# A change to a kernel

A Trainium2 kernel in raw Bass. Each change is traced through the code before it is run; then its result is given, and at the end why.

## The inputs

From the reference program:

~~~python
kernel_name = 'mk_gnn_preln_d2_gnn_r8_747c07'
~~~

The reference program's inputs, by name, type and shape:

~~~text
x: float32 [12500, 64]
src: int32 [200000]
dst: int32 [200000]
edge_attr_64: float32 [200000, 64]
L0_gnn_W_l: float32 [64, 256]
L0_gnn_b_l: float32 [256]
L0_gnn_W_r: float32 [64, 256]
L0_gnn_b_r: float32 [256]
L0_gnn_W_e: float32 [64, 256]
L0_gnn_att: float32 [4, 64]
L0_gnn_bias: float32 [64]
L0_gnn_gamma: float32 [64]
L0_gnn_beta: float32 [64]
L1_gnn_w_l: float32 [64, 64]
L1_gnn_w_r: float32 [64, 64]
L1_gnn_b: float32 [64]
~~~

## The kernel

This version passes the check below. Parts that the changes do not touch are left out, as marked.

~~~python
import numpy as np
N, E, F, H = 12500, 200000, 64, 4
NB = 98
NP = NB * 128
NT = 1563
NS = 1664
G = 128
NIT = NS // G
NHALF = NS // 16
WC = 66
MC = H * WC
AC = 329
CH = NS * 128 // 32
BIGNEG = -1.0e30
def build(nc, x, src_t, dst_t, dfirst, ea, w_l, b_l, w_r, b_r, w_e, rep, bias, v_l, v_r, cst, trow, out):
    import concourse.bass as bass
    from concourse import mybir
    f32, bf16, i32 = mybir.dt.float32, mybir.dt.bfloat16, mybir.dt.int32
    ALU, ACT, AX = mybir.AluOpType, mybir.ActivationFunctionType, mybir.AxisListType
    ds = bass.ds
    V, A, P, Q, S = nc.vector, nc.scalar, nc.tensor, nc.gpsimd, nc.sync
    def sb(name, shape, dt=f32):
        return nc.alloc_sbuf_tensor(name, shape, dt).ap()
    def dram(name, shape, dt=f32):
        return nc.dram_tensor(name, shape, dt, kind="Internal").ap()
    BIG = sb("BIG", [128, 26000 + NS * 4])
    AL = sb("AL", [128, NS * 4])
    LM = BIG[:, 26000:26000 + NS * 4]
    X0, SCR = BIG[:, 13000:13000 + NB * F], BIG[:, 19300:19300 + NB * F]
    X = AL[:, 0:NB * F]
    C = sb("C", [128, 128 + 128 + 13 + 2])
    ident, iota, sidx, padm = C[:, 0:128], C[:, 128:256], C[:, 256:269], C[:, 269:270]
    pidx = C[:, 270:271]
    Wz = sb("Wz", [128, MC])
    Wzs = sb("Wzs", [128, MC])
    Wr = sb("Wr", [65, MC])
    Wb = sb("Wb", [1, 2, MC])
    a8 = sb("a8", [128, MC])
    REP = sb("REP", [128, 256 + 192])
    W2 = sb("W2", [128, F])
    Wl2 = sb("Wl2", [128, 2, F])
    Wb5 = sb("Wb5", [5, F])
    allone = sb("allone", [128, 128])
    ones = allone[0:1, :]
    zall = sb("zall", [128, 16, 2, F])
    zo = sb("zo", [128, 2, 256])
    tmp = sb("tmp", [128, MC])
    oh = sb("oh", [128, 4, 4, 128])
    mS = sb("mS", [128, 4, 16], i32)
    mR = sb("mR", [128, 4, 16])
    alq = sb("alq", [128, 2, 64])
    lmS = sb("lmS", [128, 4, 64])
    sm = sb("sm", [128, 17, NB])
    bT = sm.rearrange("p k b -> p (k b)")[0:1, 0:NS].bitcast(i32)
    sc2 = sb("sc2", [128, 3])
    rc = sb("rc", [128, NB])
    rb = sb("rb", [128, 12, AC])
    rbf_ = rb.rearrange("p s c -> p (s c)")
    rB = rbf_[:, 0:2048].bitcast(bf16).rearrange("p (h s e) -> p h s e", h=2, e=128)
    ohT = rbf_[:, 2048:3072].rearrange("p (q s n) -> p q s n", q=2, n=128)
    hw = rbf_[:, 0:2048].rearrange("p (g h f) -> p g h f", h=4, f=F)
    PS = nc.alloc_psum_tensor("PS", [128, 8, 512], f32).ap()
    hD = dram("hD", [NP, F])
    h2D = dram("h2D", [NP, F])
    keyD = dram("keyD", [1, NS * 128 + 2])
    metaS = dram("metaS", [NHALF + 2, 128, 16], i32)
    metaR = dram("metaR", [NHALF + 2, 128, 16])
    relD = dram("relD", [NHALF + 1, 16 * 128], bf16)
    tabD = dram("tabD", [2, NS], i32)
    zD = dram("zD", [NS // 4, 128, 8 * F])
    lmD = dram("lmD", [NHALF + 2, 128, 64])
    class Tick:
        def __init__(self, name):
            self.s, self.n = nc.alloc_semaphore(name), 0
        def on(self, ins, k=1):
            ins.then_inc(self.s, k)
            self.n += k
            return ins
        def wait(self, *engines):
            for e in engines:
                e.wait_ge(self.s, self.n)
    class Flow:
        def __init__(self, name):
            self.s, self.n, self.eng = nc.alloc_semaphore(name), 0, None
        def take(self, eng, k=1):
            assert self.eng in (None, eng)
            self.eng = eng
            self.n += k
            eng.wait_ge(self.s, self.n)
        def close(self):
            if self.n:
                self.eng.wait_ge(self.s, self.n).then_inc(self.s, -self.n)
            self.n, self.eng = 0, None
    def take1(eng, sem):
        eng.wait_ge(sem, 1).then_inc(sem, -1)
    def close(*flows):
        for f in flows:
            f.close()
    sv, sa, sp, sg = Tick("sv"), Tick("sa"), Tick("sp"), Tick("sg")
    nsem = [0]
    def dsem():
        nsem[0] += 1
        return Tick(f"d{nsem[0]}")
    def dma(eng, o, i, t):
        t.on(eng.dma_start(o, i), 16)
    def v(ins):
        sv.on(ins)
        sv.wait(V)
    def barrier():
        nc.all_engine_barrier()
    def bc(ap, shape):
        return ap.to_broadcast(shape)
    dW, dC, dX, dT = dsem(), dsem(), dsem(), dsem()
    X03, X3 = (t.rearrange("p (b f) -> p b f", f=F) for t in (X0, X))
    dma(S, X03, x.rearrange("(b p) f -> p b f", p=128), dX)
    dma(A, C, cst, dC)
    dF = LM[0:1, 4800:4800 + NT].bitcast(i32)
    dma(A, dF, dfirst, dT)
    TR = LM[0:1, 0:NT]
    dma(A, TR, trow, dT)
    def by_head(t, rows):
        return t[rows, :].rearrange("p (h c) -> p h c", c=WC)
    Wz4, Wr4 = by_head(Wz, slice(0, 128)), by_head(Wr, slice(0, 65))
    a84 = by_head(a8, slice(0, 128))
    Wb4 = Wb.rearrange("p t (h c) -> p t h c", c=WC)
    dma(S, REP, rep, dW)
    dma(S, Wz4[0:64, :, 0:F], w_l.rearrange("k (h f) -> k h f", f=F), dW)
    dma(S, Wz4[64:128, :, 0:F], w_e.rearrange("k (h f) -> k h f", f=F), dW)
    dma(S, Wr4[0:64, :, 0:F], w_r.rearrange("k (h f) -> k h f", f=F), dW)
    dma(S, Wb4[:, 0, :, 0:F], b_l.rearrange("(o h f) -> o h f", o=1, f=F), dW)
    dma(S, Wb4[:, 1, :, 0:F], b_r.rearrange("(o h f) -> o h f", o=1, f=F), dW)
    dma(S, W2[0:64, :], v_l, dW)
    dma(S, W2[64:128, :], v_r, dW)
    for h in range(H):
        dma(S, Wl2[(h % 2) * 64:(h % 2) * 64 + 64, h // 2, :], w_l[:, h * F:(h + 1) * F], dW)
    dma(S, Wb5[0:4, :], b_l.rearrange("(h f) -> h f", f=F), dW)
    dma(S, Wb5[4:5, :], bias.rearrange("(o f) -> o f", o=1), dW)
    sg.on(Q.memset(allone, 1.0))
    sg.on(Q.memset(a84[:, :, 64:65], 1.0))
    sg.on(Q.memset(a84[:, :, 65:66], -1.0))
    pad = zall[0:1, 0, 0, 0:1]
    sg.on(Q.memset(pad, -5.0))
    dK = dsem()
    sg.wait(S)
    dma(S, keyD[:, 0:1], pad, dK)
    dma(S, keyD[:, NS * 128 + 1:NS * 128 + 2], pad, dK)
    TB, CMP = BIG[:, 0:2048], BIG[:, 2048:2048 + NT]
    dT.wait(V)
    dC.wait(V, P)
    prow, fbi = LM[0:1, 1600:1600 + NT], LM[0:1, 3200:3200 + NT].bitcast(i32)
    v(V.tensor_scalar(fbi, dF, 7, None, ALU.arith_shift_right))
    v(V.tensor_copy(prow, fbi))
    v(V.tensor_tensor(prow, prow, TR, ALU.add))
    v(V.memset(prow[:, 0:1], 0.0))
    sv.wait(P)
    sg.wait(P)
    for c in range(4):
        w = min(512, NT - 512 * c)
        sp.on(P.matmul(PS[:, c, 0:w], ones, prow[:, 512 * c:512 * c + w], start=True, stop=True))
    sp.wait(A)
    for c in range(4):
        w = min(512, NT - 512 * c)
        sa.on(A.copy(TB[:, 512 * c:512 * c + w], PS[:, c, 0:w]))
    sa.wait(V)
    cnt, bst, b128, eoff, bcl = (sm[:, i, 0:13] for i in range(11, 16))
    for k in range(13):
        v(V.tensor_scalar(CMP, TB[:, 0:NT], sidx[:, k:k + 1], None, ALU.is_le))
        v(V.tensor_reduce(cnt[:, k:k + 1], CMP, AX.X, ALU.add))
    v(V.tensor_scalar(cnt, cnt, -1.0, None, ALU.add))
    v(V.tensor_tensor(bst, sidx, cnt, ALU.subtract))
    v(V.tensor_scalar(b128, bst, 128.0, None, ALU.mult))
    v(V.tensor_scalar(bcl, bst, float(NB - 1), None, ALU.min))
    v(V.tensor_scalar(eoff, cnt, 128.0, None, ALU.mult))
    tI = sb("tI", [128, 3, 13], i32)
    v(V.tensor_copy(tI[:, 0, :], cnt))
    v(V.tensor_copy(tI[:, 1, :], bcl))
    v(V.tensor_copy(tI[:, 2, :], eoff))
    sv.wait(Q, S)
    dG, dB = dsem(), dsem()
    dI = AL[:, 0:NS].bitcast(i32).rearrange("p (k e) -> p k e", e=128)
    sI = AL[:, NS:2 * NS].bitcast(i32).rearrange("p (k e) -> p k e", e=128)
    for k in range(13):
        for o, t in ((dI, dst_t), (sI, src_t)):
            dG.on(Q.indirect_dma_start(o[:, k, :], None, t,
                                       bass.IndirectOffsetOnAxis(tI[:, 0, k:k + 1], 0)), 16)
    with nc.allow_non_contiguous_dma(reason="two small tables, once"):
        for r in range(2):
            dma(S, tabD[r, :].rearrange("(k p) -> p k", p=128), tI[:, 1 + r, :], dB)
    dB.wait(S)
    dG.wait(V)
    REL = BIG[:, 0:NS].rearrange("p (k e) -> p k e", e=128)
    SF = BIG[:, NS:2 * NS]
    DF = BIG[:, 2 * NS:3 * NS].rearrange("p (k e) -> p k e", e=128)
    V1, V2 = BIG[:, 3 * NS:4 * NS], BIG[:, 4 * NS:5 * NS]
    v(V.tensor_copy(SF, AL[:, NS:2 * NS].bitcast(i32)))
    v(V.tensor_copy(BIG[:, 2 * NS:3 * NS], AL[:, 0:NS].bitcast(i32)))
    for k in range(13):
        sv.on(V.tensor_scalar(REL[:, k, :], DF[:, k, :], b128[:, k:k + 1], None, ALU.subtract))
    sv.wait(V, P)
    RELf, DFf = BIG[:, 0:NS], BIG[:, 2 * NS:3 * NS]
    RB = BIG[:, 7 * NS:7 * NS + NS // 2].bitcast(bf16)
    v(V.tensor_copy(RB, RELf))
    sv.wait(S)
    dM = dsem()
    dma(S, relD[0:NHALF].rearrange("(k a) (b e) -> (a b) k e", a=8, e=128), RB.rearrange("p (k e) -> p k e", e=128), dM)
    dma(S, relD[NHALF:NHALF + 1].rearrange("a (b e) -> (a b) e", e=128), RB[0:16, 0:128], dM)
    v(V.tensor_scalar(V1, RELf, 0.0, None, ALU.is_ge))
    v(V.scalar_tensor_tensor(V2, RELf, 127.0, V1, ALU.is_le, ALU.mult))
    v(V.scalar_tensor_tensor(V1, DFf, 1.0, V2, ALU.add, ALU.mult))
    v(V.tensor_scalar(V2, V1, -1.0, None, ALU.add))
    sv.wait(S)
    dma(S, keyD[:, 1:1 + NS * 128].rearrange("o (k p e) -> (o p) k e", p=128, e=128),
        V2.rearrange("p (k e) -> p k e", e=128), dK)
    MR, MS = BIG[:, 5 * NS:6 * NS], BIG[:, 6 * NS:7 * NS].bitcast(i32)
    for which, frm, to in ((0, RELf, MR), (1, SF, MS)):
        for k in range(13):
            bk = which * 4 + k // 4
            sp.on(P.transpose(PS[:, bk, (k % 4) * 128:(k % 4) * 128 + 128], frm[:, k * 128:k * 128 + 128], ident))
        sp.wait(V)
        for q in range(4):
            w = min(512, NS - 512 * q)
            sv.on(V.tensor_copy(to[:, 512 * q:512 * q + w], PS[:, which * 4 + q, 0:w]))
    sv.wait(S)
    MR3 = MR.rearrange("p (a c) -> p a c", c=16)
    dma(S, metaR[0:NHALF].rearrange("a p c -> p a c"), MR3, dM)
    dma(S, metaR[NHALF:NHALF + 2].rearrange("a p c -> p a c"), MR3[:, 0:2, :], dM)
    MS3 = MS.rearrange("p (a c) -> p a c", c=16)
    dma(S, metaS[0:NHALF].rearrange("a p c -> p a c"), MS3, dM)
    dma(S, metaS[NHALF:NHALF + 2].rearrange("a p c -> p a c"), MS3[:, 0:2, :], dM)
    dM.wait(S)
    dK.wait(S)
    dW.wait(V, P)
    sg.wait(V)
    lin = sm[:, 5, 0:4]
    prod = tmp[:, 0:256].rearrange("p (h f) -> p h f", f=F)
    attv = REP[:, 0:256].rearrange("p (h f) -> p h f", f=F)
    def extend(w4, n):
        v(V.tensor_tensor(prod[0:n], w4[:, :, 0:F], attv[0:n], ALU.mult))
        v(V.tensor_reduce(lin[0:n], prod[0:n], AX.X, ALU.add))
        v(V.tensor_scalar(w4[:, :, 64], lin[0:n], 0.2, None, ALU.mult))
        v(V.tensor_scalar(w4[:, :, 65], lin[0:n], -0.2, None, ALU.mult))
    v(V.tensor_scalar(a84[:, :, 0:F], attv, 0.8, None, ALU.mult))
    v(V.tensor_tensor(Wb4[:, 0, :, 0:F], Wb4[:, 0, :, 0:F], Wb4[:, 1, :, 0:F], ALU.add))
    extend(Wz4, 128)
    extend(Wr4[0:64], 64)
    extend(Wb4[:, 0, :, :], 1)
    v(V.tensor_copy(Wr[64:65, :], Wb[:, 0, :]))
    v(V.tensor_copy(Wzs, Wz))
    v(V.tensor_tensor(Wzs[0:64, :], Wzs[0:64, :], Wr[0:64, :], ALU.add))
    v(V.tensor_scalar(Wl2, Wl2, 0.25, None, ALU.mult))
    v(V.tensor_scalar(Wb5[0:4, :], Wb5[0:4, :], 0.25, None, ALU.mult))
    def layernorm_relu(xin, hout, s3, t0):
        mean, var, rstd = sm[:, t0, :], sm[:, t0 + 1, :], sm[:, t0 + 2, :]
        v(V.tensor_reduce(mean, xin, AX.X, ALU.add))
        v(V.tensor_scalar(mean, mean, 1.0 / F, None, ALU.mult))
        v(V.tensor_tensor(hout, xin, bc(mean.unsqueeze(2), [128, NB, F]), ALU.subtract))
        sv.wait(A)
        sa.on(A.activation(s3, hout, ACT.Square))
        sa.wait(V)
        v(V.tensor_reduce(var, s3, AX.X, ALU.add))
        v(V.tensor_scalar(var, var, 1.0 / F, 1e-5, ALU.mult, ALU.add))
        sv.wait(A)
        sa.on(A.activation(var, var, ACT.Sqrt))
        sa.wait(V)
        v(V.reciprocal(rstd, var))
        v(V.tensor_scalar(hout, hout, 0.0, None, ALU.max))
        v(V.tensor_tensor(hout, hout, bc(rstd.unsqueeze(2), [128, NB, F]), ALU.mult))
    dX.wait(V)
    H0 = AL[:, 0:NB * F]
    H03 = H0.rearrange("p (b f) -> p b f", f=F)
    layernorm_relu(X03, H03, SCR.rearrange("p (b f) -> p b f", f=F), 8)
    sv.wait(S, P)
    dH = dsem()
    dma(S, hD.rearrange("(b p) f -> p b f", p=128), H03, dH)
    barrier()
    hT = zo.rearrange("p t c -> p (t c)")[0:65, :].rearrange("p (t c) -> p t c", c=128)
    sv.on(V.memset(hT[64:65, :, :], 1.0))
    sv.wait(P)
    at = {}
    for b in range(NB + 1):
        if b < NB:
            if b >= 2:
                P.wait_ge(sa.s, at["copy", b - 2])
            sp.on(P.transpose(PS[0:64, b % 2, 0:128], H03[:, b, :], ident))
            if b >= 4:
                A.wait_ge(sp.s, at["mul", b - 4])
            sp.wait(A)
            sa.on(A.copy(hT[0:64, b % 4, :], PS[0:64, b % 2, 0:128]))
            at["copy", b] = sa.n
        if b >= 1:
            b -= 1
            P.wait_ge(sa.s, at["copy", b])
            if b >= 4:
                P.wait_ge(sv.s, at["out", b - 4])
            sp.on(P.matmul(PS[:, 2 + b % 4, 0:MC], hT[:, b % 4, :], Wr, start=True, stop=True))
            at["mul", b] = sp.n
            sp.wait(V)
            sv.on(V.tensor_copy(BIG[:, b * MC:(b + 1) * MC], PS[:, 2 + b % 4, 0:MC]))
            at["out", b] = sv.n
    sv.wait(S)
    dma(S, bT, tabD[0:1, :], dB)
    dB.wait(S, V, P)
    dH.wait(S, Q)
    barrier()
    def sems(name, n):
        return [nc.alloc_semaphore(f"{name}{i}") for i in range(n)]
    def flows(name, n):
        return [Flow(f"{name}{i}") for i in range(n)]
    NQ = G // 4
    hs = sems("hs", 8)
    assert [q.num for q in hs] == list(range(hs[0].num, hs[0].num + 8))
    es, st, ms, mr, mb, mf = flows("es", 4), flows("st", 4), flows("ms", 4), flows("mr", 4), flows("mb", 2), flows("mf", 2)
    gf, t_rdy, zo_rdy, oh_rdy, m_rdy, dv_done, go, fin = flows("p1_", 8)
    Q.inc_swdge_sem(hs, [64] * 8, mode="add")
    for q in st:
        S.sem_inc(q.s, 16)
    S.sem_inc(mf[1].s, 1)
    S.sem_inc(dv_done.s, 4)
    def load_src(row, slot):
        S.dma_start(mS[:, slot, :], metaS[row, :, :].rearrange("a p c -> (a p) c")).then_inc(ms[slot].s, 16)
    msf = Flow("msf")
    S.sem_inc(msf.s, 2)
    for half in range(2):
        load_src(ds(half, 1), half)
    barrier()
    def load_rel_turned(row, p):
        S.dma_start(rB[:, p, :, :].rearrange("p s e -> p (s e)"),
                    relD[row, :].rearrange("a c -> (a c)").partition_broadcast(128)).then_inc(mb[p].s, 16)
    class Table:
        def __init__(self, eng, tab, i, name, top):
            self.eng, self.tab, self.i, self.top = eng, tab, i, top
            self.regs = [eng.alloc_register(f"{name}{j}") for j in range(16)]
        def __call__(self, j):
            if j % 16 == 0:
                self.eng.load(self.regs, self.tab[0:1, ds(self.i * G + j, 16)])
            return self.eng.snap(self.regs[j % 16], min_val=0, max_val=self.top)
    def ahead(eng, ap):
        eng.lower_ap(ap)
        return ap
    def load_rel(row, slot):
        S.dma_start(mR[:, slot, :], metaR[row, :, :].rearrange("a p c -> (a p) c")).then_inc(mr[slot].s, 16)
    def onehots(q):
        if q % 4 == 0:
            mrv.take(V)
        k = q % 4
        return V.tensor_tensor(oh[:, q % 4, :, :], bc(iota.unsqueeze(1), [128, 4, 128]),
                               bc(mR[:, (q // 4) % 4, 4 * k:4 * k + 4].unsqueeze(2), [128, 4, 128]), ALU.is_equal)
    def onehot(eng, q, k):
        j = 4 * (q % 4) + k
        return eng.tensor_scalar(oh[:, q % 4, k, :], iota, mR[:, (q // 4) % 4, j:j + 1], None, ALU.is_equal)
    def onehots_turned(q):
        p = (q // 4) % 2
        if q % 4 == 0:
            mb[p].take(V, 16)
        k = q % 4
        return V.tensor_scalar(ohT[:, q % 2, :, :], rB[:, p, 4 * k:4 * k + 4, :], pidx, None, ALU.is_equal)
    load_rel_turned(ds(0, 1), 0)
    for q in range(2):
        onehots_turned(q).then_inc(oh_rdy.s, 1)
    close(mb[0])
    with nc.Fori(0, NIT) as i:
        et = Table(S, tabD[1:2, :], i, "e", NT * 128 - 128)
        for j in range(G):
            if j % 16 == 12:
# ... lines 365 to 373 left out
        for j in range(G):
# ... lines 375 to 379 left out
            if j % 4 == 0:
                gf.take(Q)
            Q.indirect_dma_start(zall[:, j % 16, 0, :], None, hD,
                                 bass.IndirectOffsetOnAxis(mS[:, (j // 16) % 4, j % 16:j % 16 + 1], 0)
                                 ).then_inc(hs[q % 8], 16)
        pt = Table(P, bT, i, "pb", NB - 1)
        def turn(p):
            for j in (2 * p, 2 * p + 1):
                if j % 16 == 0:
                    take1(P, go.s)
                if j % 4 == 0:
                    P.wait_ge(hs[(j // 4) % 8], 64)
                    es[(j // 4) % 4].take(P, 64)
                ins = P.transpose(PS[:, p % 2, (j % 2) * 128:(j % 2) * 128 + 128],
                                  zall[:, j % 16, :, :].rearrange("p t f -> p (t f)"), ident)
            ins.then_inc(t_rdy.s, 1)
        def products(j):
            xr = ahead(P, BIG[:, ds(pt(j) * MC, MC)])
            if j % 4 == 0:
                oh_rdy.take(P)
            dv_done.take(P)
            if j % 2 == 0:
                zo_rdy.take(P)
            m = PS[:, 2 + j % 4, 0:MC]
            P.matmul(m, zo[:, (j // 2) % 2, (j % 2) * 128:(j % 2) * 128 + 128], Wz, start=True, stop=False)
            P.matmul(m, ohT[:, (j // 4) % 2, j % 4, :], xr, start=False, stop=True).then_inc(m_rdy.s, 1)
        turn(0)
        for p in range(G // 2):
# ... lines 408 to 411 left out
        for p in range(G // 2):
            t_rdy.take(A)
            A.copy(zo[:, p % 2, :], PS[:, p % 2, 0:256]).then_inc(zo_rdy.s, 1)
            if p % 2 == 1:
                q = p // 2
# ... lines 417 to 419 left out
        def keep_alpha(half):
            V.tensor_copy(AL[:, ds(i * (4 * G) + 64 * half, 64)], alq[:, half % 2, :])
        for j in range(G):
            m_rdy.take(V)
# ... lines 424 to 429 left out
            for h in range(H):
                m = PS[:, 2 + j % 4, h * WC:(h + 1) * WC]
                k = V.scalar_tensor_tensor(m, m, 0.0, a84[:, h, :], ALU.max, ALU.mult,
                                           accum_out=alq[:, (j // 16) % 2, 4 * (j % 16) + h:4 * (j % 16) + h + 1])
            k.then_inc(dv_done.s, 1)
            if j % 16 == 15:
# ... lines 436 to 441 left out
    for q in st:
        S.wait_ge(q.s, 16)
    D, Fl, AT = BIG[:, 0:CH + 2], BIG[:, 6660:6660 + CH + 1], BIG[:, 13320:13320 + CH]
    dD = dsem()
    kf = keyD[0, :]
    for h in range(4):
# ... lines 448 to 452 left out
    def move(q, o, i):
        if q % 2:
            sa.on(A.copy(o, i))
        else:
            sv.on(V.tensor_copy(o, i))
# ... lines 458 to 472 left out
    B = D[:, 0:CH]
# ... lines 474 to 477 left out
        def d(ap):
            return ap[:, ::-1] if backwards else ap
# ... lines 480 to 504 left out
    FWD = LM
# ... lines 506 to 517 left out
    for q in range(26):
        frm, to = (AT, AL4) if q < 13 else (B, LM4)
# ... lines 520 to 524 left out
        for r in range(4):
            c = 4 * k + r
            sp.on(P.transpose(PS[:, q % 4, r * 128:r * 128 + 128], frm[:, c * 128:c * 128 + 128], ident))
        sp.wait(A if q % 2 else V)
        move(q, to[:, 4 * k:4 * k + 4, :, :], PS[:, q % 4, :].rearrange("p (c j h) -> p c j h", c=4, h=4))
        marks.append((sv.n, sa.n))
    sv.wait(S)
    sa.wait(S)
    dL = dsem()
    LM3 = LM.rearrange("p (a c) -> p a c", c=64)
    dma(S, lmD[0:NHALF].rearrange("a p c -> p a c"), LM3, dL)
    dma(S, lmD[NHALF:NHALF + 2].rearrange("a p c -> p a c"), LM3[:, 0:2, :], dL)
# ... lines 537 to 539 left out
    sa.wait(V)
    sg.on(Q.memset(rb[:, :, 264:265], 1.0))
    sg.on(Q.memset(BIG[:, 16000:26000], 0.0))
    sg.wait(P)
    v(V.memset(BIG[:, 0:16000], 0.0))
    dL.wait(V, S)
    v(V.memset(BIG[:, 26000:32300], 0.0))
    hb = zall.rearrange("p (q s) t f -> p q s t f", s=4)
    hq, ml = flows("hq", 4), flows("ml", 4)
    o2_rdy, hx, hz, x_rdy, px_rdy, ag_rdy, rbf, hbf, c2_acc, lm_st, mrf, mrv, mrq = flows("p2_", 13)
    def load_maxima(row, slot):
        S.dma_start(lmS[:, slot, :], lmD[row, :, :].rearrange("a p c -> (a p) c")).then_inc(ml[slot].s, 16)
# ... lines 552 to 568 left out
    with nc.Fori(0, NIT) as i:
# ... lines 570 to 583 left out
        for q in range(NQ):
            k = q % 4
            alq4 = ahead(A, AL[:, ds(i * (4 * G) + 16 * q, 16)].rearrange("p (s h) -> p s h", h=4))
            rbf.take(A, {0: 2, 2: 0}.get(q, 1))
            r = rb[:, 4 * (q % 3):4 * (q % 3) + 4, :]
            A.copy(r[:, :, 256:260], alq4).then_inc(hx.s, 1)
            if k == 0:
                ml[(q // 4) % 4].take(A, 16)
            A.copy(r[:, :, 260:264], lmS[:, (q // 4) % 4, 16 * k:16 * k + 16].rearrange("p (s h) -> p s h", h=4)
                   ).then_inc(lm_st.s, 1)
            hq[k].take(A, 16)
            A.copy(r[:, :, 265:329], hb[:, k, :, 1, :]).then_inc(hz.s, 1)
            lm_st.take(A)
            for n in range(4):
                ins = A.activation(r[:, n, 192:256], hb[:, k, n, 0, :], ACT.Copy, scale=r[:, n, 259:260])
            ins.then_inc(x_rdy.s, 1)
        for q in range(NQ):
# ... lines 601 to 606 left out
            Q.tensor_tensor(r[:, :, 0:192].rearrange("p s (h f) -> p s h f", f=F),
                            bc(hb[:, q % 4, :, 0, :].unsqueeze(2), [128, 4, 3, F]),
                            bc(r[:, :, 256:259].unsqueeze(3), [128, 4, 3, F]), ALU.mult).then_inc(px_rdy.s, 1)
        for j in range(G):
            if j % 4 == 0:
# ... lines 612 to 615 left out
            P.matmul(PS[:, j % 8, 0:AC], oh[:, (j // 4) % 4, j % 4, :], rb[:, 4 * ((j // 4) % 3) + j % 4, :],
                     start=True, stop=True).then_inc(ag_rdy.s, 1)
        vt = Table(V, bT, i, "wb", NB - 1)
        for j in range(G):
            a = ahead(V, BIG[:, ds(vt(j) * AC, AC)])
            if j % 4 == 3:
                ag_rdy.take(V)
# ... lines 623 to 625 left out
            else:
                c2_acc.take(V)
                ag_rdy.take(V)
            V.tensor_tensor(a, a, PS[:, j % 8, 0:AC], ALU.add).then_inc(c2_acc.s, 1)
            if j % 16 == 9:
                mrv.take(V)
# ... lines 632 to 637 left out
        S.wait_ge(ml[half].s, 16)
    S.sem_inc(mrv.s, 1)
    barrier()
    ACC = BIG[:, 0:NB * AC].rearrange("p (b c) -> p b c", c=AC)
    es3 = ACC[:, :, 265:329]
    den, Mx, ct = ACC[:, :, 256:260], ACC[:, :, 260:264], ACC[:, :, 264]
    SM = sm
    ac1 = SM[:, 1, :]
    def sm4(k):
        return SM[:, k:k + 4, :].rearrange("p k b -> p (k b)").rearrange("p (b h) -> p b h", h=4)
    as4, w4 = sm4(2), sm4(6)
    v(V.tensor_scalar(rc, ct, 1.0, None, ALU.max))
    v(V.reciprocal(rc, rc))
    v(V.tensor_scalar(ac1, ct, 1.0, -1.0, ALU.min, ALU.add))
    v(V.tensor_scalar(ac1, ac1, -BIGNEG, None, ALU.mult))
    v(V.tensor_tensor(Mx, Mx, bc(ac1.unsqueeze(2), [128, NB, 4]), ALU.add))
    GB = 7
    NG = NB // GB
    zg = AL[:, 0:2 * GB * 128].rearrange("p (t g c) -> p t g c", t=2, c=128)
    hDv = hD.rearrange("(b p) f -> p b f", p=128)
    dZ = [dsem(), dsem()]
    z4 = zo.rearrange("p t (u c) -> p (t u) c", c=128)
    at = {}
    def self_loop_inputs(g):
        t, bs = g % 2, slice(g * GB, (g + 1) * GB)
        if g >= 2:
            S.wait_ge(sp.s, at["turn", (g - 1) * GB - 1])
            V.wait_ge(sp.s, at["turn", (g - 1) * GB - 1])
        dma(S, zg[:, t, :, 0:F], hDv[:, bs, :], dZ[t])
        sv.on(V.tensor_tensor(zg[:, t, :, F:128], es3[:, bs, :], bc(rc[:, bs].unsqueeze(2), [128, GB, F]), ALU.mult))
        at["in", g] = sv.n, dZ[t].n
    sp.on(P.matmul(PS[:, 7, 0:MC], ones, Wb[:, 0, :], start=True, stop=True))
    sp.wait(V)
    v(V.tensor_copy(tmp, PS[:, 7, 0:MC]))
    self_loop_inputs(0)
    for b in range(NB + 1):
        if b < NB:
            g, u = b // GB, b % GB
            if u == 0:
                if g + 1 < NG:
                    self_loop_inputs(g + 1)
                P.wait_ge(sv.s, at["in", g][0])
                P.wait_ge(dZ[g % 2].s, at["in", g][1])
            if b >= 2:
                P.wait_ge(sa.s, at["copy", b - 2])
            sp.on(P.transpose(PS[:, b % 2, 0:128], zg[:, g % 2, u, :], ident))
            at["turn", b] = sp.n
            if b >= 4:
                A.wait_ge(sp.s, at["mul", b - 4])
            sp.wait(A)
            sa.on(A.copy(z4[:, b % 4, :], PS[:, b % 2, 0:128]))
            at["copy", b] = sa.n
        if b >= 1:
            b -= 1
            m = PS[:, 2 + b % 6, 0:MC]
            if b >= 6:
                P.wait_ge(sv.s, at["sum", b - 6])
            P.wait_ge(sa.s, at["copy", b])
            sp.on(P.matmul(m, z4[:, b % 4, :], Wzs, start=True, stop=True))
            at["mul", b] = sp.n
            sp.wait(V)
            v(V.tensor_tensor(m, m, tmp, ALU.add))
            for h in range(H):
                w = slice(h * WC, (h + 1) * WC)
                k = V.scalar_tensor_tensor(m[:, w], m[:, w], 0.0, a84[:, h, :], ALU.max, ALU.mult,
                                           accum_out=as4[:, b, h:h + 1])
            sv.on(k)
            at["sum", b] = sv.n
    sv.wait(V)
    v(V.tensor_tensor(w4, Mx, as4, ALU.max))
    v(V.tensor_tensor(Mx, Mx, w4, ALU.subtract))
    v(V.tensor_tensor(as4, as4, w4, ALU.subtract))
    sv.wait(A)
    sa.on(A.activation(Mx, Mx, ACT.Exp))
    sa.on(A.activation(as4, as4, ACT.Exp))
    sa.wait(V)
    v(V.tensor_tensor(den, den, Mx, ALU.mult))
    v(V.tensor_tensor(den, den, as4, ALU.add))
    v(V.tensor_scalar(w4, den, 1e-16, None, ALU.add))
    v(V.reciprocal(w4, w4))
    v(V.tensor_tensor(Mx, Mx, w4, ALU.mult))
    v(V.tensor_tensor(as4, as4, w4, ALU.mult))
    v(V.tensor_tensor(den, den, w4, ALU.mult))
    ow = sm4(10)
    v(V.tensor_copy(ow, Mx))
# ... lines 723 to 725 left out
    at = {}
    def own_inputs(g):
        t = g % 2
        if g >= 2:
            S.wait_ge(sg.s, at["own", (g - 1) * GB - 1])
        dma(S, zg[:, t, :, 0:F], hDv[:, g * GB:(g + 1) * GB, :], dZ[t])
        at["in", g] = dZ[t].n
# ... lines 733 to 735 left out
    for b in range(NB + 3):
        if b < NB:
# ... lines 738 to 742 left out
            if b >= 8:
                Q.wait_ge(sv.s, at["agg", b - 8])
            sg.on(Q.tensor_tensor(hw[:, b % 8], bc(zg[:, g % 2, u, 0:F].unsqueeze(1), [128, 4, F]),
                                  bc(as4[:, b, :].unsqueeze(2), [128, 4, F]), ALU.mult))
            at["own", b] = sg.n
            a = ACC[:, b, 0:256]
            a4 = a.rearrange("p (h f) -> p h f", f=F)
            v(V.tensor_tensor(a4, a4, bc(ow[:, b, :].unsqueeze(2), [128, H, F]), ALU.mult))
            V.wait_ge(sg.s, at["own", b])
            sv.on(V.tensor_tensor(a, a, hw[:, b % 8].rearrange("p h f -> p (h f)"), ALU.add))
            at["agg", b] = sv.n
            k = b % 2
            if b >= 2:
                P.wait_ge(sa.s, at["copy", b - 2])
            P.wait_ge(sv.s, at["agg", b])
            P.transpose(PS[:, k, 0:128], ACC[:, b, 0:128], ident)
            P.transpose(PS[:, k, 128:256], ACC[:, b, 128:256], ident)
            sp.on(P.transpose(PS[0:5, k, 256:384], ACC[:, b, 256:261], ident))
            at["turn", b] = sp.n
            if b >= 4:
                A.wait_ge(sp.s, at["mul", b - 4])
            A.wait_ge(sp.s, at["turn", b])
            A.copy(aT[:, b % 4, :], PS[:, k, 0:256])
            sa.on(A.copy(a5[:, b % 4, :], PS[0:5, k, 256:384]))
            at["copy", b] = sa.n
        if 1 <= b <= NB:
            c = b - 1
            k, y = c % 4, PS[:, 2 + c % 6, 0:F]
            P.wait_ge(sa.s, at["copy", c])
            if c >= 6:
                P.wait_ge(sv.s, at["out", c - 6])
            P.matmul(y, aT[:, k, 0:128], Wl2[:, 0, :], start=True, stop=False)
            P.matmul(y, aT[:, k, 128:256], Wl2[:, 1, :], start=False, stop=False)
            sp.on(P.matmul(y, a5[:, k, :], Wb5, start=False, stop=True))
            at["mul", c] = sp.n
        if b >= 3:
            c = b - 3
            V.wait_ge(sp.s, at["mul", c])
            sv.on(V.tensor_copy(Y3[:, c, :], PS[:, 2 + c % 6, 0:F]))
            at["out", c] = sv.n
    sv.wait(V)
    sa.wait(V)
    barrier()
    dma(S, X3, x.rearrange("(b p) f -> p b f", p=128), dX)
    YC3, SQ3, Z2 = ACC[:, :, 64:128], ACC[:, :, 128:192], ACC[:, :, 192:320]
    gam, bet, b1 = REP[:, 256:320], REP[:, 320:384], REP[:, 384:448]
    part, mu, sc = rb[:, 0, 0:F], rb[:, 1, 0:F], rb[:, 2, 0:F]
    def total(t3, to, scale):
        v(V.tensor_reduce(part, t3.rearrange("p b f -> p f b"), AX.X, ALU.add))
        sv.wait(P)
        sp.on(P.matmul(PS[:, 0, 0:F], allone, part, start=True, stop=True))
        sp.wait(V)
        v(V.tensor_scalar(to, PS[:, 0, 0:F], scale, None, ALU.mult))
    def whole(ap):
        return bc(ap.unsqueeze(1), [128, NB, F])
    v(V.tensor_scalar(Y3[:, NB - 1, :], Y3[:, NB - 1, :], padm, None, ALU.mult))
    total(Y3, mu, 1.0 / N)
    v(V.tensor_tensor(YC3, Y3, whole(mu), ALU.subtract))
    v(V.tensor_scalar(YC3[:, NB - 1, :], YC3[:, NB - 1, :], padm, None, ALU.mult))
    sv.wait(A)
    sa.on(A.activation(SQ3, YC3, ACT.Square))
    sa.wait(V)
    total(SQ3, sc, 1.0 / N)
    v(V.tensor_scalar(sc, sc, 1e-5, None, ALU.add))
    sv.wait(A)
    sa.on(A.activation(sc, sc, ACT.Sqrt))
    sa.wait(V)
    v(V.reciprocal(sc, sc))
    v(V.tensor_tensor(sc, sc, gam, ALU.mult))
    v(V.tensor_tensor(YC3, YC3, whole(sc), ALU.mult))
    v(V.tensor_tensor(YC3, YC3, whole(bet), ALU.add))
    v(V.tensor_scalar(YC3, YC3, 0.0, None, ALU.max))
    dX.wait(V)
    v(V.tensor_tensor(X3, X3, YC3, ALU.add))
    layernorm_relu(X3, YC3, SQ3, 8)
# ... lines 818 to 827 left out
    Q.inc_swdge_sem(g1, [64] * 8, mode="add")
# ... lines 829 to 832 left out
    with nc.Fori(0, NIT) as i:
# ... lines 834 to 851 left out
        for j in range(G):
# ... lines 853 to 857 left out
            P.matmul(PS[:, j % 8, 0:F], oh[:, (j // 4) % 4, j % 4, :], zall[:, j % 16, 0, :],
                     start=True, stop=True).then_inc(a3_rdy.s, 1)
        vt = Table(V, bT, i, "ub", NB - 1)
        onehots(0).then_inc(o3_rdy.s, 1)
        for j in range(G):
# ... lines 863 to 866 left out
            c3_acc.take(V)
            V.tensor_tensor(a, a, PS[:, j % 8, 0:F], ALU.add).then_inc(c3_acc.s, 1)
            if j % 4 == 3:
                V.sem_inc(gf.s, 1)
# ... lines 871 to 880 left out
    at = {}
    dO = dsem()
    outv = out.rearrange("(b p) f -> p b f", p=128)
    for b in range(NB + 1):
        if b < NB:
            if b >= 2:
                P.wait_ge(sa.s, at["copy", b - 2])
            sp.on(P.transpose(PS[:, b % 2, 0:128], Z2[:, b, :], ident))
            if b >= 4:
                A.wait_ge(sp.s, at["mul", b - 4])
            sp.wait(A)
            sa.on(A.copy(z4[:, b % 4, :], PS[:, b % 2, 0:128]))
            at["copy", b] = sa.n
        if b >= 1:
            b -= 1
            P.wait_ge(sa.s, at["copy", b])
            if b >= 6:
                P.wait_ge(sv.s, at["out", b - 6])
# ... lines 899 to 907 left out
def kernel(**inputs):
# ... lines 909 to 914 left out
    arrays = {
# ... lines 916 to 922 left out
        "rep": np.tile(np.concatenate([a["L0_gnn_att"].reshape(-1), a["L0_gnn_gamma"], a["L0_gnn_beta"],
# ... lines 924 to 928 left out
    arrays["cst"] = np.concatenate([np.eye(128), np.tile(p[None, :], (128, 1)), p[:, None] + 128 * np.arange(13)[None, :],
# ... lines 930 to 933 left out
    aps = [nc.dram_tensor(k, t.shape, mybir.dt.from_np(t.dtype), kind="ExternalInput").ap() for k, t in arrays.items()]
    out = nc.dram_tensor("out", (NP, F), mybir.dt.float32, kind="ExternalOutput").ap()
# ... lines 936 to 939 left out
~~~

## The check

Each version is built for the chip and then run in the instruction-level simulator with its race detector on. The run must end, and the outputs must be finite and agree with the reference within bounds. A version can fail by a data race, a semaphore race, a deadlock, NaN or inf, wrong values, a read of memory that it has not written, or a refusal by the build. The simulator fills memory that was never written with NaN and refuses most reads of bytes that still belong to an earlier tile.

## Change 1, to the kernel above

~~~diff
--- before.py
+++ after.py
@@ -26,15 +26,17 @@
     BIG = sb("BIG", [128, 26000 + NS * 4])
     AL = sb("AL", [128, NS * 4])
     LM = BIG[:, 26000:26000 + NS * 4]
-    X0, SCR = BIG[:, 13000:13000 + NB * F], BIG[:, 19300:19300 + NB * F]
+    X0, SCR = BIG[:, 0:NB * F], BIG[:, NB * F:2 * NB * F]
+    def tab(k):
+        return BIG[:, 12560 + k * NS:12560 + (k + 1) * NS]
     X = AL[:, 0:NB * F]
     C = sb("C", [128, 128 + 128 + 13 + 2])
     ident, iota, sidx, padm = C[:, 0:128], C[:, 128:256], C[:, 256:269], C[:, 269:270]
     pidx = C[:, 270:271]
     Wz = sb("Wz", [128, MC])
     Wzs = sb("Wzs", [128, MC])
-    Wr = sb("Wr", [65, MC])
-    Wb = sb("Wb", [1, 2, MC])
+    Wr = sb("Wr", [128, 2, MC])
+    Wb = BIG[0:1, 32070:32070 + 2 * MC].rearrange("p (t c) -> p t c", c=MC)
     a8 = sb("a8", [128, MC])
     REP = sb("REP", [128, 256 + 192])
     W2 = sb("W2", [128, F])
@@ -112,21 +114,26 @@
         return ap.to_broadcast(shape)
     dW, dC, dX, dT = dsem(), dsem(), dsem(), dsem()
     X03, X3 = (t.rearrange("p (b f) -> p b f", f=F) for t in (X0, X))
+    dF = tab(7)[0:1, 0:NT].bitcast(i32)
+    dma(A, dF, dfirst, dT)
+    TR = tab(8)[0:1, 0:NT]
+    dma(S, TR, trow, dT)
+    dma(A, C, cst, dC)
+    dT.wait(S)
     dma(S, X03, x.rearrange("(b p) f -> p b f", p=128), dX)
-    dma(A, C, cst, dC)
-    dF = LM[0:1, 4800:4800 + NT].bitcast(i32)
-    dma(A, dF, dfirst, dT)
-    TR = LM[0:1, 0:NT]
-    dma(A, TR, trow, dT)
     def by_head(t, rows):
         return t[rows, :].rearrange("p (h c) -> p h c", c=WC)
-    Wz4, Wr4 = by_head(Wz, slice(0, 128)), by_head(Wr, slice(0, 65))
+    Wz4 = by_head(Wz, slice(0, 128))
+    Wr4 = Wr.rearrange("p t (h c) -> p t h c", c=WC)
     a84 = by_head(a8, slice(0, 128))
     Wb4 = Wb.rearrange("p t (h c) -> p t h c", c=WC)
     dma(S, REP, rep, dW)
     dma(S, Wz4[0:64, :, 0:F], w_l.rearrange("k (h f) -> k h f", f=F), dW)
     dma(S, Wz4[64:128, :, 0:F], w_e.rearrange("k (h f) -> k h f", f=F), dW)
-    dma(S, Wr4[0:64, :, 0:F], w_r.rearrange("k (h f) -> k h f", f=F), dW)
+    sg.on(Q.memset(Wr, 0.0))
+    sg.wait(S)
+    for t in range(2):
+        dma(S, Wr4[64 * t:64 * t + 64, t, :, 0:F], w_r.rearrange("k (h f) -> k h f", f=F), dW)
     dma(S, Wb4[:, 0, :, 0:F], b_l.rearrange("(o h f) -> o h f", o=1, f=F), dW)
     dma(S, Wb4[:, 1, :, 0:F], b_r.rearrange("(o h f) -> o h f", o=1, f=F), dW)
     dma(S, W2[0:64, :], v_l, dW)
@@ -136,6 +143,8 @@
     dma(S, Wb5[0:4, :], b_l.rearrange("(h f) -> h f", f=F), dW)
     dma(S, Wb5[4:5, :], bias.rearrange("(o f) -> o f", o=1), dW)
     sg.on(Q.memset(allone, 1.0))
+    ONE = tab(1)[:, 0:NT]
+    sg.on(Q.memset(ONE, 1.0))
     sg.on(Q.memset(a84[:, :, 64:65], 1.0))
     sg.on(Q.memset(a84[:, :, 65:66], -1.0))
     pad = zall[0:1, 0, 0, 0:1]
@@ -144,10 +153,10 @@
     sg.wait(S)
     dma(S, keyD[:, 0:1], pad, dK)
     dma(S, keyD[:, NS * 128 + 1:NS * 128 + 2], pad, dK)
-    TB, CMP = BIG[:, 0:2048], BIG[:, 2048:2048 + NT]
+    TB, CMP = tab(0), tab(6)[:, 0:NT]
     dT.wait(V)
     dC.wait(V, P)
-    prow, fbi = LM[0:1, 1600:1600 + NT], LM[0:1, 3200:3200 + NT].bitcast(i32)
+    prow, fbi = tab(9)[0:1, 0:NT], tab(10)[0:1, 0:NT].bitcast(i32)
     v(V.tensor_scalar(fbi, dF, 7, None, ALU.arith_shift_right))
     v(V.tensor_copy(prow, fbi))
     v(V.tensor_tensor(prow, prow, TR, ALU.add))
@@ -162,10 +171,10 @@
         w = min(512, NT - 512 * c)
         sa.on(A.copy(TB[:, 512 * c:512 * c + w], PS[:, c, 0:w]))
     sa.wait(V)
+    sg.wait(V)
     cnt, bst, b128, eoff, bcl = (sm[:, i, 0:13] for i in range(11, 16))
     for k in range(13):
-        v(V.tensor_scalar(CMP, TB[:, 0:NT], sidx[:, k:k + 1], None, ALU.is_le))
-        v(V.tensor_reduce(cnt[:, k:k + 1], CMP, AX.X, ALU.add))
+        v(V.scalar_tensor_tensor(CMP, TB[:, 0:NT], sidx[:, k:k + 1], ONE, ALU.is_le, ALU.mult, accum_out=cnt[:, k:k + 1]))
     v(V.tensor_scalar(cnt, cnt, -1.0, None, ALU.add))
     v(V.tensor_tensor(bst, sidx, cnt, ALU.subtract))
     v(V.tensor_scalar(b128, bst, 128.0, None, ALU.mult))
@@ -177,8 +186,8 @@
     v(V.tensor_copy(tI[:, 2, :], eoff))
     sv.wait(Q, S)
     dG, dB = dsem(), dsem()
-    dI = AL[:, 0:NS].bitcast(i32).rearrange("p (k e) -> p k e", e=128)
-    sI = AL[:, NS:2 * NS].bitcast(i32).rearrange("p (k e) -> p k e", e=128)
+    dI = tab(2).bitcast(i32).rearrange("p (k e) -> p k e", e=128)
+    sI = tab(3).bitcast(i32).rearrange("p (k e) -> p k e", e=128)
     for k in range(13):
         for o, t in ((dI, dst_t), (sI, src_t)):
             dG.on(Q.indirect_dma_start(o[:, k, :], None, t,
@@ -187,18 +196,37 @@
         for r in range(2):
             dma(S, tabD[r, :].rearrange("(k p) -> p k", p=128), tI[:, 1 + r, :], dB)
     dB.wait(S)
+    def layernorm_relu(xin, hout, s3, t0):
+        mean, var, rstd = sm[:, t0, :], sm[:, t0 + 1, :], sm[:, t0 + 2, :]
+        v(V.tensor_reduce(mean, xin, AX.X, ALU.add))
+        v(V.tensor_scalar(mean, mean, 1.0 / F, None, ALU.mult))
+        v(V.tensor_tensor(hout, xin, bc(mean.unsqueeze(2), [128, NB, F]), ALU.subtract))
+        sv.wait(A)
+        sa.on(A.activation(s3, hout, ACT.Square))
+        sa.wait(V)
+        v(V.tensor_reduce(var, s3, AX.X, ALU.add))
+        v(V.tensor_scalar(var, var, 1.0 / F, 1e-5, ALU.mult, ALU.add))
+        sv.wait(A)
+        sa.on(A.activation(var, var, ACT.Sqrt))
+        sa.wait(V)
+        v(V.reciprocal(rstd, var))
+        v(V.scalar_tensor_tensor(hout, hout, 0.0, bc(rstd.unsqueeze(2), [128, NB, F]), ALU.max, ALU.mult))
+    dX.wait(V)
+    H0 = AL[:, 0:NB * F]
+    H03 = H0.rearrange("p (b f) -> p b f", f=F)
+    layernorm_relu(X03, H03, SCR.rearrange("p (b f) -> p b f", f=F), 8)
+    sv.wait(S)
+    dH = dsem()
+    dma(S, hD.rearrange("(b p) f -> p b f", p=128), H03, dH)
     dG.wait(V)
-    REL = BIG[:, 0:NS].rearrange("p (k e) -> p k e", e=128)
-    SF = BIG[:, NS:2 * NS]
-    DF = BIG[:, 2 * NS:3 * NS].rearrange("p (k e) -> p k e", e=128)
-    V1, V2 = BIG[:, 3 * NS:4 * NS], BIG[:, 4 * NS:5 * NS]
-    v(V.tensor_copy(SF, AL[:, NS:2 * NS].bitcast(i32)))
-    v(V.tensor_copy(BIG[:, 2 * NS:3 * NS], AL[:, 0:NS].bitcast(i32)))
+    RELf, SF, DFf, V1, V2 = tab(4), tab(5), tab(6), tab(7), tab(8)
+    REL, DF = (t.rearrange("p (k e) -> p k e", e=128) for t in (RELf, DFf))
+    v(V.tensor_copy(SF, tab(3).bitcast(i32)))
+    v(V.tensor_copy(DFf, tab(2).bitcast(i32)))
     for k in range(13):
         sv.on(V.tensor_scalar(REL[:, k, :], DF[:, k, :], b128[:, k:k + 1], None, ALU.subtract))
     sv.wait(V, P)
-    RELf, DFf = BIG[:, 0:NS], BIG[:, 2 * NS:3 * NS]
-    RB = BIG[:, 7 * NS:7 * NS + NS // 2].bitcast(bf16)
+    RB = BIG[:, 31200:31200 + NS // 2].bitcast(bf16)
     v(V.tensor_copy(RB, RELf))
     sv.wait(S)
     dM = dsem()
@@ -211,7 +239,7 @@
     sv.wait(S)
     dma(S, keyD[:, 1:1 + NS * 128].rearrange("o (k p e) -> (o p) k e", p=128, e=128),
         V2.rearrange("p (k e) -> p k e", e=128), dK)
-    MR, MS = BIG[:, 5 * NS:6 * NS], BIG[:, 6 * NS:7 * NS].bitcast(i32)
+    MR, MS = tab(9), tab(10).bitcast(i32)
     for which, frm, to in ((0, RELf, MR), (1, SF, MS)):
         for k in range(13):
             bk = which * 4 + k // 4
@@ -227,79 +255,60 @@
     MS3 = MS.rearrange("p (a c) -> p a c", c=16)
     dma(S, metaS[0:NHALF].rearrange("a p c -> p a c"), MS3, dM)
     dma(S, metaS[NHALF:NHALF + 2].rearrange("a p c -> p a c"), MS3[:, 0:2, :], dM)
-    dM.wait(S)
-    dK.wait(S)
     dW.wait(V, P)
     sg.wait(V)
     lin = sm[:, 5, 0:4]
     prod = tmp[:, 0:256].rearrange("p (h f) -> p h f", f=F)
     attv = REP[:, 0:256].rearrange("p (h f) -> p h f", f=F)
     def extend(w4, n):
-        v(V.tensor_tensor(prod[0:n], w4[:, :, 0:F], attv[0:n], ALU.mult))
-        v(V.tensor_reduce(lin[0:n], prod[0:n], AX.X, ALU.add))
-        v(V.tensor_scalar(w4[:, :, 64], lin[0:n], 0.2, None, ALU.mult))
-        v(V.tensor_scalar(w4[:, :, 65], lin[0:n], -0.2, None, ALU.mult))
+        v(V.tensor_tensor(prod[n], w4[:, :, 0:F], attv[n], ALU.mult))
+        v(V.tensor_reduce(lin[n], prod[n], AX.X, ALU.add))
+        v(V.tensor_scalar(w4[:, :, 64], lin[n], 0.2, None, ALU.mult))
+        v(V.tensor_scalar(w4[:, :, 65], lin[n], -0.2, None, ALU.mult))
     v(V.tensor_scalar(a84[:, :, 0:F], attv, 0.8, None, ALU.mult))
     v(V.tensor_tensor(Wb4[:, 0, :, 0:F], Wb4[:, 0, :, 0:F], Wb4[:, 1, :, 0:F], ALU.add))
-    extend(Wz4, 128)
-    extend(Wr4[0:64], 64)
-    extend(Wb4[:, 0, :, :], 1)
-    v(V.tensor_copy(Wr[64:65, :], Wb[:, 0, :]))
+    extend(Wz4, slice(0, 128))
+    for t in range(2):
+        extend(Wr4[64 * t:64 * t + 64, t], slice(64 * t, 64 * t + 64))
+    extend(Wb4[:, 0, :, :], slice(0, 1))
     v(V.tensor_copy(Wzs, Wz))
-    v(V.tensor_tensor(Wzs[0:64, :], Wzs[0:64, :], Wr[0:64, :], ALU.add))
+    v(V.tensor_tensor(Wzs[0:64, :], Wzs[0:64, :], Wr[0:64, 0, :], ALU.add))
     v(V.tensor_scalar(Wl2, Wl2, 0.25, None, ALU.mult))
     v(V.tensor_scalar(Wb5[0:4, :], Wb5[0:4, :], 0.25, None, ALU.mult))
-    def layernorm_relu(xin, hout, s3, t0):
-        mean, var, rstd = sm[:, t0, :], sm[:, t0 + 1, :], sm[:, t0 + 2, :]
-        v(V.tensor_reduce(mean, xin, AX.X, ALU.add))
-        v(V.tensor_scalar(mean, mean, 1.0 / F, None, ALU.mult))
-        v(V.tensor_tensor(hout, xin, bc(mean.unsqueeze(2), [128, NB, F]), ALU.subtract))
-        sv.wait(A)
-        sa.on(A.activation(s3, hout, ACT.Square))
-        sa.wait(V)
-        v(V.tensor_reduce(var, s3, AX.X, ALU.add))
-        v(V.tensor_scalar(var, var, 1.0 / F, 1e-5, ALU.mult, ALU.add))
-        sv.wait(A)
-        sa.on(A.activation(var, var, ACT.Sqrt))
-        sa.wait(V)
-        v(V.reciprocal(rstd, var))
-        v(V.tensor_scalar(hout, hout, 0.0, None, ALU.max))
-        v(V.tensor_tensor(hout, hout, bc(rstd.unsqueeze(2), [128, NB, F]), ALU.mult))
-    dX.wait(V)
-    H0 = AL[:, 0:NB * F]
-    H03 = H0.rearrange("p (b f) -> p b f", f=F)
-    layernorm_relu(X03, H03, SCR.rearrange("p (b f) -> p b f", f=F), 8)
-    sv.wait(S, P)
-    dH = dsem()
-    dma(S, hD.rearrange("(b p) f -> p b f", p=128), H03, dH)
     barrier()
-    hT = zo.rearrange("p t c -> p (t c)")[0:65, :].rearrange("p (t c) -> p t c", c=128)
-    sv.on(V.memset(hT[64:65, :, :], 1.0))
+    sp.on(P.matmul(PS[:, 0, 0:MC], ones, Wb[:, 0, :], start=True, stop=True))
+    sp.wait(V)
+    v(V.tensor_copy(tmp, PS[:, 0, 0:MC]))
     sv.wait(P)
+    z4 = zo.rearrange("p t (u c) -> p (t u) c", c=128)
     at = {}
-    for b in range(NB + 1):
-        if b < NB:
-            if b >= 2:
-                P.wait_ge(sa.s, at["copy", b - 2])
-            sp.on(P.transpose(PS[0:64, b % 2, 0:128], H03[:, b, :], ident))
-            if b >= 4:
-                A.wait_ge(sp.s, at["mul", b - 4])
+    for p in range(NB // 2 + 1):
+        if p < NB // 2:
+            if p >= 2:
+                P.wait_ge(sa.s, at["copy", p - 2])
+            sp.on(P.transpose(PS[:, p % 2, 0:128], H0[:, 128 * p:128 * p + 128], ident))
+            if p >= 4:
+                A.wait_ge(sp.s, at["mul", 2 * p - 7])
             sp.wait(A)
-            sa.on(A.copy(hT[0:64, b % 4, :], PS[0:64, b % 2, 0:128]))
-            at["copy", b] = sa.n
-        if b >= 1:
-            b -= 1
-            P.wait_ge(sa.s, at["copy", b])
-            if b >= 4:
-                P.wait_ge(sv.s, at["out", b - 4])
-            sp.on(P.matmul(PS[:, 2 + b % 4, 0:MC], hT[:, b % 4, :], Wr, start=True, stop=True))
-            at["mul", b] = sp.n
-            sp.wait(V)
-            sv.on(V.tensor_copy(BIG[:, b * MC:(b + 1) * MC], PS[:, 2 + b % 4, 0:MC]))
-            at["out", b] = sv.n
+            sa.on(A.copy(z4[:, p % 4, :], PS[:, p % 2, 0:128]))
+            at["copy", p] = sa.n
+        if p >= 1:
+            p -= 1
+            P.wait_ge(sa.s, at["copy", p])
+            for b in (2 * p, 2 * p + 1):
+                if b >= 6:
+                    P.wait_ge(sv.s, at["out", b - 6])
+                m = PS[:, 2 + b % 6, 0:MC]
+                sp.on(P.matmul(m, z4[:, p % 4, :], Wr[:, b % 2, :], start=True, stop=True))
+                at["mul", b] = sp.n
+                sp.wait(V)
+                sv.on(V.tensor_tensor(BIG[:, b * MC:(b + 1) * MC], m, tmp, ALU.add))
+                at["out", b] = sv.n
     sv.wait(S)
     dma(S, bT, tabD[0:1, :], dB)
     dB.wait(S, V, P)
+    dM.wait(S)
+    dK.wait(S)
     dH.wait(S, Q)
     barrier()
     def sems(name, n):
@@ -656,7 +665,6 @@
     zg = AL[:, 0:2 * GB * 128].rearrange("p (t g c) -> p t g c", t=2, c=128)
     hDv = hD.rearrange("(b p) f -> p b f", p=128)
     dZ = [dsem(), dsem()]
-    z4 = zo.rearrange("p t (u c) -> p (t u) c", c=128)
     at = {}
     def self_loop_inputs(g):
         t, bs = g % 2, slice(g * GB, (g + 1) * GB)
@@ -666,9 +674,6 @@
         dma(S, zg[:, t, :, 0:F], hDv[:, bs, :], dZ[t])
         sv.on(V.tensor_tensor(zg[:, t, :, F:128], es3[:, bs, :], bc(rc[:, bs].unsqueeze(2), [128, GB, F]), ALU.mult))
         at["in", g] = sv.n, dZ[t].n
-    sp.on(P.matmul(PS[:, 7, 0:MC], ones, Wb[:, 0, :], start=True, stop=True))
-    sp.wait(V)
-    v(V.tensor_copy(tmp, PS[:, 7, 0:MC]))
     self_loop_inputs(0)
     for b in range(NB + 1):
         if b < NB:
~~~

### Trace

1. The hunks in order.
   - `X0`, `SCR` move to BIG columns 0–6272 and 6272–12544. `tab(k)` names 1664-column slots from 12560. `Wr` becomes [128, 2, 264] and `Wb` a view at BIG 32070 on partition 0.
   - Loads: `dF` in tab(7), `TR` in tab(8) through S, then `dT.wait(S)` before the x load. `Wr` is zeroed on Q and `w_r` is loaded twice.
   - `ONE` in tab(1). `TB`, `CMP`, `prow`, `fbi` go to tab(0), tab(6), tab(9), tab(10). The count becomes one op with `accum_out`.
   - `dI`, `sI` go to tab(2), tab(3). The layernorm and the hD store move ahead of `dG.wait(V)`, with relu and scale fused.
   - `RELf`, `SF`, `DFf`, `V1`, `V2` are tab(4) to tab(8); RB is at 31200; MR, MS are tab(9), tab(10).
   - The `dM`, `dK` waits move to the end of setup. `extend` takes slices.
   - The right projection runs on block pairs, with PSUM banks 0–1 and 2–7, `z4`, and bias from `tmp`.
   - The later computation of `tmp` and the later definition of `z4` go.

2. Bounds and space. BIG has 26000 + 6656 = 32656 columns. tab(10) spans 29200–30864, RB 31200–32032, Wb 32070–32598. All are inside and disjoint. SBUF per partition: Wr grows from 1056 to 2112 bytes and the separate Wb of 2112 bytes goes, so the total falls by 1056.

3. Start loads. `dT` gets 16 from A and 16 from S, and both S and V wait for 32, the full count. No partial count is relied on. x lands in 0–6272, away from every tab.

4. `sg.on(Q.memset(Wr, 0.0))` followed by `sg.wait(S)` asks for sg ≥ 1 before the `w_r` DMAs. That first increment is the memset's own, attached to the instruction. The DMAs fill rows 0–63 of t=0 and rows 64–127 of t=1, columns 0:64 of each head. The opposite halves stay zero, and V touches Wr only after `dW.wait(V, P)` and `sg.wait(V)`.

5. Counting. Is ONE written before it is read? The added `sg.wait(V)` stands after all memsets and before the k loop. `scalar_tensor_tensor(CMP, TB, sidx, ONE, is_le, mult, accum_out)` yields the comparison times 1, summed over 1563 columns; these counts are exact in fp32. The attention code uses the same accumulator form with a mult, so the sum is the additive one. Both SBUF tensors start at partition 0, so the Trainium skill's VectorE warning on two inputs in different quadrants does not apply. `v` waits before cnt is read. TB needs 1563 columns, and A writes 512+512+512+27, inside tab(0).

6. Gathers against layernorm. Q's indirect DMAs write 15888–19216 while V and A work in BIG 0–12544 and AL 0–6272. The index columns are in tI, untouched. Layernorm statistics use sm rows 8–10, while the still needed `b128` is row 13. No overlap appears. A's Square waits on sv, and V waits on sa before reading SCR. The fused op gives max(hout, 0) times rstd, the same as the two old ops.

7. Reuse of tabs. DFf takes CMP's slot after the counts. V1 takes dF's and V2 takes TR's, both last read by V in the prow steps. MR takes prow's slot: P read prow, A waited on sp, V on sa, so the chain closes it. MS takes fbi's slot, which only V used. SF reads sI after `dG.wait(V)`.

8. `extend` for t=1: `prod[64:128]`, `Wr4[64:128, 1]`, `attv[64:128]` and `lin[64:128]` all start at partition 64. The multiply's shapes are [64, 4, 64]. Columns 64 and 65 of the own half are then written. Wzs adds `Wr[0:64, 0, :]`, the proper w_r half. For Wb, `extend` fills columns 64 and 65 of t=0, so the ones matmul reads only written columns.

9. Bias. After the barrier P computes ones × Wb into bank 0, and V copies it to tmp after `sp.wait(V)`. `sv.wait(P)` precedes the first transpose into bank 0, which closes the bank conflict. allone reached P through the earlier `sg.wait(P)`. H0 is ordered by V's own waits, the barrier and that `sv.wait(P)`.

10. Pair loop, values. The transpose of `H0[:, 128p:128p+128]` puts block 2p on rows 0–63 and block 2p+1 on rows 64–127. `Wr[:, b % 2, :]` has the matching half, with zeros elsewhere. The pair p=48 covers blocks 96 and 97; all 98 are made. H0 is fully written over its 6272 columns.

11. Pair loop, slots.
   - p=0: transpose to bank 0 and copy to z4 slot 0. p=1: bank 1, slot 1, then matmuls b=0, 1 to banks 2 and 3.
   - p=4: slot 0 was last read by blocks 0 and 1. The wait is at["mul", 1], and 2p−7 = 1 matches. The transpose waits for copy 2, which released bank 0.
   - b=6 reuses bank 2 and waits for out 0. b=97 reuses bank 7 and waits for out 91.
   - p=48: the wait is mul 89, the second block of pair 44. Every key exists before use.
   A stays on banks 0–1 and V on 2–7, and V's add has one PSUM input, m, with tmp in SBUF.

12. Does the output overwrite a DMA source, now that dM and dK are waited later? The last output column is 98·264 = 25872, and V2 = tab(8) begins exactly at 12560 + 8·1664 = 25872. MR, MS and RB lie above. The pad source in zall is untouched as well. The tabs below 25872 have only finished readers: the P transposes were waited through sp before V's copies. `dM.wait(S)`, `dK.wait(S)` and the barrier come before metadata loads or gathers into zall. hD's source AL is kept until `dH.wait(S, Q)`.

13. bT lands in sm after `sv.wait(S)`. V has finished its statistics, and A's Sqrt was waited earlier. P's reads of z4 precede the barrier through V's waits, so pass one may refill zo. BIG's projection columns are ordered to P by `sv.wait(S)` and the barrier.

14. tmp must survive until the self-loop sum. Its printed writers are `prod`, before the copy, and the copy itself. Some lines between are left out; no printed line rewrites it. Wb's columns are reused as LM only after its matmul, and its later reader is gone. `z4` is now defined before all its uses, and the local parameter `tab` in Table shadows the helper harmlessly.

15. Weighing. No fault follows from the printed lines. The riskiest new access is V writing projection columns while DMAs still read V2; the exact boundary at 25872 closes it, with the later dM and dK waits covering the remainder. The small doubt left is hidden use of tmp. The forecast is a pass.

Verdict before the run: it passes the check (chance of passing: 90 in 100).

### Result

The version passed the check.

## Why change 1 passed

A near version failed with a data race:

~~~text
RaceCondition: Single-core race (core 0)
WRITE(BIG) without proper synchronization with prior op READ(BIG) that updates d5 to 48, but this WRITE only waited on d5 >= 0. The prior op is SDMA packets on HWDGE queue of SP (qSPDynamicHW) engines 0,1,2,3,4,5,6,7,8,9,10,11,12,13,14,15 (#24 on engine 0).
Prior Instruction I-285 :  SP DMACopy wait:S[sv]>=52 out=[dt.float32@keyD_set+1:[[128, 128], [16384, 13], [1, 128]]] in=[dt.float32@BIG_set+25856:[[32656, 128], [128, 13], [1, 128]]] queue=qSPDynamicHW mode=Copy oob_is_err=True cce_op=AluOpType.bypass single_packet=False ant_dge_precooked=True  update:S[d5]+=16
[cut]
~~~

From that version to this one:

~~~diff
--- before.py
+++ after.py
@@ -29,5 +29,5 @@
     X0, SCR = BIG[:, 0:NB * F], BIG[:, NB * F:2 * NB * F]
     def tab(k):
-        return BIG[:, 12544 + k * NS:12544 + (k + 1) * NS]
+        return BIG[:, 12560 + k * NS:12560 + (k + 1) * NS]
     X = AL[:, 0:NB * F]
     C = sb("C", [128, 128 + 128 + 13 + 2])
~~~

The easiest place to break was the last projection block against the key store's source. The change moved `dM.wait(S)` and `dK.wait(S)` behind the pair loop, so the DMA that reads V2 may still run while V writes BIG. Block 97 writes columns 97·264 = 25608 to 25872. With base 12560, V2 = tab(8) starts at 12560 + 8·1664 = 25872, exactly where the projection ends; MR, MS and RB lie higher.

The near version used base 12544, which puts V2 at 25856. Its message shows I-285 reading `BIG_set+25856` and raising d5 to 48, which is `dK`'s third increment. Sixteen columns, 25856 to 25871, were shared. The printed part of the message, which is cut, does not name the writer's instruction; likely it is `V.tensor_tensor(BIG[:, b * MC:(b + 1) * MC], m, tmp, ALU.add)` at b = 97, which had waited on d5 >= 0 only.

The old kernel's V2 also lay under projection columns, but there `dK.wait(S)` stood before `barrier()` and the loop. The deciding rule, that an engine may overwrite a DMA's source only once the DMA is known to be complete, here by the wait for its full completion count, comes from the message; the Trainium skill's DMA page says that only the full count means the transfer has landed.

On a chip. No chip run of this version is shown, and a pass in the simulator leaves that open.

The trace in hindsight. The forecast was right. Step 12 decided it: it put the projection's end and V2's start both at 25872, and step 15 ranked this boundary as the riskiest access. Step 11 is false at "b=97 reuses bank 7": 97 % 6 = 1, so `2 + b % 6` gives bank 3. Its wait for out 91 is right, since block 91 used bank 3 too, so the conclusion holds. Step 14 rested partly on left-out lines for the survival of `tmp`; the pass settles that doubt for the simulator.

To carry over. When a change moves DMA completion waits behind a loop that writes the same buffer, compute the last column that the loop writes and compare it with the first column of every DMA source still in flight.
